# A change to a kernel

A Trainium2 kernel in raw Bass. Each change is traced through the code before it is run; then its result is given, and at the end why.

## The inputs

From the reference program:

~~~python
kernel_name = 'mk_metaformer_d1_conv_nchw256_r2_ce81ca'
~~~

The reference program's inputs, by name, type and shape:

~~~text
x: float32 [4, 128, 32, 32]
L0_conv_offset_w: float32 [27, 128, 3, 3]
L0_conv_offset_b: float32 [27]
L0_conv_dcn_w: float32 [128, 128, 3, 3]
L0_ffn_W_gat: float32 [128, 16]
L0_ffn_att_src: float32 [4, 4]
L0_ffn_att_dst: float32 [4, 4]
L0_ffn_b_gat: float32 [16]
L0_ffn_ln_gamma: float32 [16]
L0_ffn_ln_beta: float32 [16]
L0_ffn_W1: float32 [4, 128, 256]
L0_ffn_b1: float32 [4, 256]
L0_ffn_W2: float32 [4, 256, 128]
L0_ffn_b2: float32 [4, 128]
L0_ffn_edge_index: int32 [2, 524288]
~~~

## The kernel

This version passes the check below. Parts that the changes do not touch are left out, as marked.

~~~python
from contextlib import ExitStack
import concourse.bass as bass
from concourse import mybir
P = 128
ALU = mybir.AluOpType
ACT = mybir.ActivationFunctionType
AX = mybir.AxisListType
F32 = mybir.dt.float32
BF16 = mybir.dt.bfloat16
I32 = mybir.dt.int32
RMAX = bass.bass_isa.ReduceOp.max
class Steps:
# ... lines 13 to 19 left out
def metaformer(nc, x, offw, offb, dcnw, wgat, att_s, att_d, b_gat, ln_g, ln_b, w1, b1, w2, b2, edges, out,
               general_always=False):
    B, C, H, W = x.shape
# ... lines 23 to 26 left out
    K = 9
# ... lines 28 to 32 left out
    EC = edges.shape[1] // P
    EPS_C, EPS_T = 1e-6, 1e-5
    SEG = 256
    NSEG = EC // SEG
    CAP = 56
    PCAP = 16
    PICKED = 104
    OWN = 56
    REST = 96
    SUB = 10
    NSUB = NT // 4
    PC = SUB * NSUB
# ... lines 45 to 47 left out
    assert PC == OWN + REST // 4 and EC % SEG == 0 and NSEG * 2 == NT and M == LO * LO and NE == 4
    with ExitStack() as ctx:
# ... lines 50 to 57 left out
        lo_rows = nc.dram_tensor("lo_rows", [PC, P], BF16)
# ... lines 59 to 61 left out
        PH, PW = H + 2, W + 2
# ... lines 63 to 66 left out
        def late(shape):
# ... lines 68 to 71 left out
            assert late_at[0] <= B * PH * PW
# ... lines 73 to 76 left out
        arena = sb("arena", [P, 2 * EC + 2 * K * 4 * C])
        cell = arena[:, 2 * EC:].rearrange("p (u k c f) -> p u k c f", u=2, k=K, c=4)
        YI = TB * NE * C
        CELLS = 2 * EC
        assert CELLS == 2 * YI
        n_flat = n_tok[:, :, :].rearrange("p t c -> p (t c)")
        y_img = [flat.rearrange("p (i e c) -> p i e c", i=TB, e=NE) for flat in
                 (n_flat, arena[:, 0:YI], arena[:, YI:2 * YI], arena[:, CELLS:CELLS + YI])]
# ... lines 85 to 87 left out
        t_norm.append(arena[:, CELLS + YI:CELLS + YI + HW].rearrange("p (i c) -> p i c", i=TB))
        AFTER = CELLS + YI + HW
        NSC, NST = 6912, 2 * K * C
        scratch = sb("scratch", [P, NSC])
        samp = scratch[:, NSC - NST:].rearrange("p (u k c) -> p u k c", u=2, k=K)
        ident = sb("ident", [P, P])
# ... lines 94 to 106 left out
        CODES = PARTS * P
        GROUPS = NT // PARTS
        iota_i = arena[:, CELLS:CELLS + CODES].bitcast(I32)
        att_products = arena[:, CELLS + CODES:CELLS + CODES + HE]
        RING = 4
        edge_ring = scratch[:, 2048:2048 + RING * 2 * SEG].bitcast(I32).rearrange("p (r s e) -> p r s e", r=RING, s=2)
# ... lines 113 to 119 left out
        dve_gate = sb("dve_gate", [P, 64])
# ... lines 121 to 131 left out
        pairs1 = sb("pairs1", [P, NSEG * PCAP])
        pairs2 = sb("pairs2", [P, PICKED + 8])
        lost = sb("lost", [P, 2])
        pk_i = sb("pk_i", [P, 6, PC], I32)
        pk_src = sb("pk_src", [P, PC], I32)
        pk_row = sb("pk_row", [P, PC])
        pk_lo = sb("pk_lo", [P, PC], BF16)
        pk_lo_f = sb("pk_lo_f", [P, OWN])
        lo_digits = sb("lo_digits", [P // 2, P], BF16)
        pk_code = sb("pk_code", [P, PC])
        pk_hi = sb("pk_hi", [P, PC])
        pk_group = sb("pk_group", [P, PC])
        pk_void = sb("pk_void", [P, PC])
        pk_bound = sb("pk_bound", [P, 2, PC])
        pk_out = sb("pk_out", [P, 2, PC])
# ... lines 147 to 169 left out
        val = scratch[:, PAIRS:PAIRS + 2 * SUB * VAL].rearrange("p (u c v) -> p u c v", u=2, v=VAL)
        hi_hot = scratch[:, PAIRS + 2 * SUB * VAL:PAIRS + 2 * SUB * (VAL + NT)].rearrange("p (u c i) -> p u c i", u=2, i=NT)
        assert VAL + NT <= P // 2
        NR = 10
        code_hot = arena[:, AFTER:AFTER + NR * CODES].rearrange("p (r l) -> p r l", r=NR)
        assert SUB % NR == 0
        SPREAD = PAIRS + 2 * SUB * (VAL + NT)
        spread = scratch[:, SPREAD:SPREAD + NR * GROUPS * VAL].rearrange("p (r i v) -> p r i v", r=NR, i=GROUPS)
        GROUP = SPREAD + NR * GROUPS * VAL
        group_hot = scratch[:, GROUP:GROUP + 2 * SUB * GROUPS].rearrange("p (u c i) -> p u c i", u=2, i=GROUPS)
        assert GROUP + 2 * SUB * GROUPS <= 6656
        hid = scratch[:, 0:2048].rearrange("p (f t) -> p f t", f=4)
        wins_flat = scratch[:, PAIRS:PAIRS + NT * NE * NE]
        lost_to = scratch[:, PAIRS + NT * NE * NE:PAIRS + NT * NE * (NE + 2)].rearrange("p (n i e) -> p n i e", n=2, i=NT)
        sums = late([P, NT, VAL])
        dn = late([P, 6, NT, HEADS])
        DGROUPS = [(0, 4), (4, 8), (8, SUB)]
        score = late([P, NT, NE])
        gate = late([P, NT, NE])
        cmp = scratch[:, 6656:6912].rearrange("p (n i) -> p n i", n=8)
        general_i = sb("general_i", [P, 1], I32)
        GC = 8
        g_edge = sb("g_edge", [P, 2, GC], I32)
        g_int = sb("g_int", [P, 2, GC], I32)
        g_lohi = sb("g_lohi", [P, 2, GC])
        beta_mean = sb("beta_mean", [P, NE])
        act_gate = sb("act_gate", [P, 4])
        off_sb = arena[:, 0:NT * NOFF].rearrange("p (t c) -> p t c", c=NOFF)
        TK = NT * K
        OROWS = 8
        NCH = H // OROWS
        col_sums = scratch[:, NSC - 2 * OROWS * W - NOFF:NSC - NOFF].rearrange("p (u f) -> p u f", u=2)
        add_taps = scratch[:, NSC - NOFF:NSC]
        (py, px, cy, cx, hy0, hy1, hx0, hx1, mask) = (
            arena[:, NT * NOFF + n * TK:NT * NOFF + (n + 1) * TK].rearrange("p (t k) -> p t k", k=K) for n in range(9))
        (cy_i, cx_i, by_i, bx_i) = (
            arena[:, NT * NOFF + (9 + n) * TK:NT * NOFF + (10 + n) * TK].bitcast(I32).rearrange("p (t k) -> p t k", k=K)
            for n in range(4))
        at = AFTER + NR * CODES
# ... lines 209 to 225 stand in the diff
            bounds = []
            for k, z in ((c0 + BLOCK, 4.5), (c0 + 1, -4.5)):
                rank = k * (1.0 - 1.0 / (9.0 * k) + z / (3.0 * k ** 0.5)) ** 3
                bounds.append(min(max(int((1.0 - rank / 64.0) * GROUPS), 0), GROUPS - 1))
            return bounds[0], bounds[1] + 1
        def step_window(s):
            bounds = [window(c) for c in range(s * SUB, (s + 1) * SUB)]
            return min(b[0] for b in bounds), max(b[1] for b in bounds)
        CORNERS = 12
        BY_ACT = 7
        QUARTER = [range(0, 2), range(2, 5), range(5, 7), range(7, SUB)]
        banks = [ctx.enter_context(nc.psum_tensor(f"bank{n}", [P, 512], F32)) for n in range(8)]
        x_in = [sem(f"x_in{b}") for b in range(B)]
        w_in, offw_in = sem("w_in"), sem("offw_in")
        ident_ready, ring_ready, pad_ready, add_ready = (sem(n) for n in ("ident_ready", "ring_ready", "pad_ready",
                                                                          "add_ready"))
        cols_done, cols_copied = sem("cols_done"), sem("cols_copied")
        e_in = [sem(f"e_in{r}") for r in range(RING)]
        pool_step = sem("pool_step")
        x_turned, x_copied = sem("x_turned"), sem("x_copied")
        var_ready, root_done = sem("var_ready"), sem("root_done")
        general_known = sem("general_known")
        g_rows_in = [[sem(f"general_{n}_in{u}") for n in ("src", "dst")] for u in range(2)]
        (g_step, g_free, g_edges_in, g_idx, g_lg, g_ex, g_spread, g_used, g_sums, g_gate) = (
            sem("general_" + n) for n in ("step", "free", "edges_in", "idx", "lg", "ex", "spread", "used", "sums",
                                          "gate"))
        normed, n_turned, n_copied = sem("normed"), sem("n_turned"), sem("n_copied")
        cells_out = [sem(f"cells_out{b}") for b in range(B)]
        off_done, off_read, mask_done = sem("off_done"), sem("off_read"), sem("mask_done")
        dve = sem("dve")
        sampled = sem("sampled")
# ... lines 257 to 266 left out
        picked, rest_in, rest_picked, rest_out = (sem(n) for n in ("picked", "rest_in", "rest_picked", "rest_out"))
        lost_ready, lost_done = sem("lost_ready"), sem("lost_done")
# ... lines 269 to 271 left out
        lo_out, lo_in, lo_ready, dst_done = sem("lo_out"), [sem(f"lo_in{u}") for u in range(2)], sem("lo_ready"), sem("dst_done")
        spread_ready, spread_used = sem("spread_ready"), sem("spread_used")
# ... lines 274 to 284 left out
                  (b2_sb[:, :, :], b2.partition_broadcast(P))]
        PARAMS += [(small[:, n, :], v.partition_broadcast(P)) for n, v in enumerate(
            (att_s.rearrange("h e -> (h e)"), att_d.rearrange("h e -> (h e)"), b_gat, ln_g, ln_b))]
        @block.sync
        def _(sp):
            for b in range(B):
                sp.dma_start(chan[:, b * HW:(b + 1) * HW], x[b].rearrange("c h w -> c (h w)")).then_inc(x_in[b], 16)
            sp.wait_ge(pad_ready, 1)
            sp.dma_start(offw_sb[:, :, 0:NOFF], offw).then_inc(offw_in, 16)
            for dst, src in PARAMS:
                sp.dma_start(dst, src).then_inc(w_in, 16)
            for b in range(B):
                sp.wait_ge(normed, b + 1)
                n = b * TB
                sp.dma_start(cells[b][:, 0:C].rearrange("(i p) c -> p i c", p=P), n_tok[:, n:n + TB, :]).then_inc(cells_out[b], 16)
                sp.dma_start(cells[b][P - W:HW - W, C:2 * C].rearrange("(i p) c -> p i c", p=P), n_tok[:, n + 1:n + TB, :])\
                    .then_inc(cells_out[b], 16)
                sp.dma_start(cells[b][0:P - W, C:2 * C], n_tok[W:P, n, :]).then_inc(cells_out[b], 16)
            def segment(it):
                if it >= RING:
                    sp.wait_ge(hot_ready, it - RING + 1)
                for s in range(2):
                    sp.dma_start(edge_ring[:, it % RING, s, :],
                                 edges[s].rearrange("(p e) -> p e", p=P)[:, it * SEG:(it + 1) * SEG]).then_inc(e_in[it % RING], 16)
            def rows(b):
                sp.wait_ge(rows_ready, b + 1)
                i = slice(b * TB, (b + 1) * TB)
                r = slice(b * HW, (b + 1) * HW)
                sp.dma_start(src_rows[r, :].rearrange("(i p) c -> p i c", p=P), trow[:, i, :]).then_inc(rows_out, 16)
                sp.dma_start(dst_rows[r, :].rearrange("(i p) c -> p i c", p=P), a_dst[:, i, :]).then_inc(rows_out, 16)
            for it in range(NSEG):
# ... lines 316 to 323 stand in the diff
                    .then_inc(lo_in[p % 2], 16)
            early = OWN // SUB
            sp.wait_ge(digits_copied, 1)
# ... lines 327 to 349 stand in the diff
                digits_in(p)
            sp.wait_ge(general_known, 1)
            general = sp.value_load(general_i[0:1, 0:1], min_val=0, max_val=1)
            with sp.If(general == 1):
                with sp.Fori(0, EC // GC) as it:
                    sp.wait_ge(g_free, it + 1)
                    for s in range(2):
                        sp.dma_start(g_edge[:, s, :], edges[s].rearrange("(p e) -> p e", p=P)[:, bass.ds(it * GC, GC)])\
                            .then_inc(g_edges_in, 16)
            for g in range(NT // 4):
                sp.wait_ge(res_copied, g + 1)
                b, h = divmod(g, TB // 4)
                sp.dma_start(out[b].rearrange("c h w -> c (h w)")[:, h * 512:(h + 1) * 512],
                             chan[:, g * 512:(g + 1) * 512]).then_inc(res_out, 16)
            sp.wait_ge(res_out, 16 * (NT // 4))
        @block.gpsimd
        def _(pool):
            st = Steps(pool_step)
            st.add(nc.gpsimd.memset(ident[:, :], 0.0))
            pool.wait_ge(pool_step, st.now())
            nc.gpsimd.affine_select(out=ident[:, :], in_=ident[:, :], compare_op=ALU.not_equal, fill=1.0,
                                    base=0, pattern=[[-1, P]], channel_multiplier=1).then_inc(ident_ready, 1)
            nc.gpsimd.memset(ringed[:, :, ::PH - 1, :], 0.0)
            nc.gpsimd.memset(ringed[:, :, 1:PH - 1, ::PW - 1], 0.0).then_inc(ring_ready, 1)
            st.add(nc.gpsimd.memset(last_row[:, :], 1.0))
            pool.wait_ge(pool_step, st.now())
            st.add(nc.gpsimd.affine_select(out=last_row[:, :], in_=last_row[:, :], compare_op=ALU.is_ge, fill=0.0,
                                           base=-(P - 1), pattern=[[0, P]], channel_multiplier=1))
            st.add(nc.gpsimd.iota(iota_i[:, :], [[1, CODES]], base=0, channel_multiplier=0))
            st.add(nc.gpsimd.iota(part_i[:, 0:1], [[0, 1]], base=0, channel_multiplier=1))
            st.add(nc.gpsimd.iota(by_i, [[0, B], [P // W, TB], [1, 3], [0, 3]], base=-1, channel_multiplier=0))
            st.add(nc.gpsimd.iota(bx_i, [[0, NT], [0, 3], [1, 3]], base=-1, channel_multiplier=0))
            st.add(nc.gpsimd.iota(lanes[:, :, :], [[4, LO // 4], [1, 4]], base=0, channel_multiplier=0,
                                  allow_small_or_imprecise_dtypes=True))
            assert st.n == POOL_CONST, st.n
            for c in range(0, PC, BLOCK):
                lo, hi = window(c)
                nc.gpsimd.memset(pk_bound[:, 0, c:c + BLOCK], float(lo))
                ins = nc.gpsimd.memset(pk_bound[:, 1, c:c + BLOCK], float(hi - 1))
            ins.then_inc(bounds_ready, 1)
            for t in range(NT):
                u = t % 2
                if t % TB == 0:
                    pool.wait_ge(cells_out[t // TB], 48)
                    pool.wait_ge(sampled, t // TB + 1)
                for g in range(3):
                    if t >= 2:
                        pool.wait_ge(turned, 3 * (t - 2) + g + 1)
                    for k in range(3 * g, 3 * g + 3):
                        nc.gpsimd.indirect_dma_start(
                            cell[:, u, k, :, :].rearrange("p c f -> p (c f)"), None, squares[t // TB],
                            bass.IndirectOffsetOnAxis(ap=idx_i[:, t, k:k + 1], axis=0))\
                            .then_inc(cells_in[3 * u + g], 16)
            pool.wait_ge(amax_ready, 1)
            nc.gpsimd.partition_all_reduce(amax[:, :], amax_p[:, :], P, RMAX).then_inc(amax_done, 1)
            pool.wait_ge(rows_out, 32 * B)
            for p in range(NSUB):
                u = p % GOT
                if p == 0:
                    pool.wait_ge(pair_idx_ready, 1)
                if p * SUB < OWN <= (p + 1) * SUB - 1:
                    pool.wait_ge(pair_idx_ready, 2)
                if p >= GOT:
# ... lines 413 to 418 stand in the diff
            pool.wait_ge(lost_ready, 1)
            nc.gpsimd.partition_all_reduce(lost_all[:, :], lost[:, 0:1], P, RMAX).then_inc(lost_done, 1)
            pool.wait_ge(general_known, 1)
            general = pool.value_load(general_i[0:1, 0:1], min_val=0, max_val=1)
            with pool.If(general == 1):
                nc.gpsimd.memset(pool_gate[:, 0:2], 0.0).then_inc(g_gate, 1)
                with pool.Fori(0, EC // GC // 2) as it:
                    for u in range(2):
                        pool.wait_ge(g_idx, 2 * it + u + 1)
                        pool.wait_ge(g_gate, 2 * it + u + 1)
                        nc.gpsimd.tensor_tensor(pool_gate[:, 0:1], ident[:, 0:1], ident[:, 1:2], ALU.add).then_inc(g_gate, 1)
                        for c in range(GC):
                            nc.gpsimd.indirect_dma_start(
                                src_got[:, 0, c, :], None, src_rows[:, :],
                                bass.IndirectOffsetOnAxis(ap=src_idx[:, 0, c:c + 1], axis=0)).then_inc(g_rows_in[u][0], 16)
                            nc.gpsimd.indirect_dma_start(
                                dst_got[:, 0, c, :], None, dst_rows[:, :],
                                bass.IndirectOffsetOnAxis(ap=dst_idx[:, 0, c:c + 1], axis=0)).then_inc(g_rows_in[u][1], 16)
            pool.wait_ge(gates_ready, 1)
            for g in range(NT // 4):
                for t in range(4 * g, 4 * g + 2):
                    ins = nc.gpsimd.tensor_scalar(y_of(t)[:, 1, :], y_of(t)[:, 1, :], gate[:, t, 1:2], None, ALU.mult)
                ins.then_inc(second_weighed, 1)
        @block.tensor
        def _(pe):
            pe.wait_ge(ident_ready, 1)
            for b in range(B):
                pe.wait_ge(x_in[b], 16)
                for h in range(2):
                    g = 2 * b + h
                    if g >= 2:
                        pe.wait_ge(x_copied, g - 1)
                    for q in range(4):
                        t = 4 * g + q
                        mm = nc.tensor.transpose(banks[6 + g % 2][:, q * P:(q + 1) * P], chan[:, t * P:(t + 1) * P], ident[:, :])
# ... lines 454 to 465 left out
            for b in range(B):
                pe.wait_ge(normed, b + 1)
                for h in range(2):
# ... lines 469 to 471 left out
                    for q in range(4):
                        mm = nc.tensor.transpose(banks[2 + g % 2][:, q * P:(q + 1) * P], n_tok[:, 4 * g + q, :], ident[:, :])
                    mm.then_inc(n_turned, 1)
                pe.wait_ge(n_copied, 2 * b + 2)
                for j in range(NCH):
# ... lines 477 to 479 left out
                    for ki in range(3):
                        at = (b * PH + j * OROWS + ki) * PW
                        mm = nc.tensor.matmul(banks[m % 2][0:96, 0:OROWS * PW],
                                              offw_sb[:, 3 * ki:3 * ki + 3, :].rearrange("p k c -> p (k c)"),
                                              padded[:, at:at + OROWS * PW], start=(ki == 0), stop=(ki == 2))
# ... lines 485 to 490 left out
            def turn(m):
# ... lines 492 to 494 left out
                for j in range(3):
                    for c in range(4):
                        mm = nc.tensor.matmul(banks[m % 2][:, j * P:(j + 1) * P], cell[:, t % 2, 3 * g + j, c, :], ident[:, :],
# ... lines 498 to 526 left out
            def turn_tokens(b, h, bank):
                for q in range(4):
                    mm = nc.tensor.transpose(banks[bank][:, q * P:(q + 1) * P], t_norm[b][:, 4 * h + q, :], ident[:, :])
# ... lines 530 to 537 left out
            def up(n, f):
                s, e = divmod(n, NE)
                pe.wait_ge(t_copied, s + 1)
                if n >= 1:
                    pe.wait_ge(hid_ready, NF * (n - 1) + f + 1)
                nc.tensor.matmul(banks[4 + f][:, :], w1_sb[:, e, f * P:(f + 1) * P], chan[:, s * 512:(s + 1) * 512],
                                 start=True, stop=True).then_inc(up_done, 1)
            def down(n):
                e = n % NE
                pe.wait_ge(hid_ready, NF * n + NF)
                if n >= 1:
                    pe.wait_ge(y_ready, n)
                for q in range(4):
                    for f in range(NF):
                        mm = nc.tensor.matmul(banks[6][:, q * C:(q + 1) * C],
                                              hid[:, (n % 2) * NF + f, q * P:(q + 1) * P], w2_sb[:, e, f, :],
                                              start=(f == 0), stop=(f == NF - 1))
                mm.then_inc(down_done, 1)
            pe.wait_ge(w_att_ready, 1)
            for m in range(3 * NT):
# ... lines 558 to 563 left out
                if n >= 0 and f < NF:
                    up(n, f)
                if n >= 1 and f == NF:
                    down(n - 1)
# ... lines 568 to 579 left out
            n0 = (3 * NT - FIRST_UP) // 3 - 1
            assert (3 * NT - FIRST_UP) % 3 == 0 and n0 == 20
            down(n0)
            pe.wait_ge(pair_idx_ready, 1)
            pe.wait_ge(conv_read, NT - 1)
            early = OWN // SUB * SUB
            nc.tensor.transpose(banks[2][0:early, 0:P], pk_lo_f[:, 0:early], ident[:, :]).then_inc(digits_turned, 1)
            up(n0 + 1, 0)
            up(n0 + 1, 1)
# ... lines 589 to 598 left out
            mm.then_inc(spread_used, NR)
            down(n0 + 1)
            up(n0 + 2, 0)
            up(n0 + 2, 1)
            pe.wait_ge(hist_copied, 1)
            hv = hist_sb[:, :].rearrange("l (i h) -> l h i", h=2)
            for h in range(2):
                nc.tensor.matmul(banks[7][:, ROW:ROW + NT], fold[:, h, :], hv[:, h, :], start=(h == 0), stop=(h == 1))
            pe.wait_ge(rows_ready, B)
            nc.tensor.matmul(banks[7][:, 0:ROW], last_row[:, :], trow[:, NT - 1, :], start=True, stop=True)\
                .then_inc(last_done, 1)
            def dst_logits(p):
                pe.wait_ge(lo_ready, p + 1)
                if p == 0:
                    pe.wait_ge(last_read, 1)
                else:
                    pe.wait_ge(pair_lg, p)
                lo, hi = step_window(p)
                i0, n = NT // GROUPS * lo, NT // GROUPS * (hi - lo) * HEADS
                for g, (c0, c1) in enumerate(DGROUPS):
                    for c in range(c0, c1):
                        at = (c - c0) * P
                        mm = nc.tensor.matmul(banks[(2, 3, 7)[g]][:, at:at + n], lo_turned[:, p % 2, c, :],
                                              a_dst_heads[:, :, i0:i0 + n // HEADS], start=True, stop=True)
                    mm.then_inc(dst_done, 1)
            def add_pairs(s, u, e, last=False):
                for col in QUARTER[e]:
                    pe.wait_ge(spread_ready, SUB * s + col + 1)
                    r = (s * SUB + col) % NR
                    lo, hi = window(s * SUB + col)
                    for q in range(PARTS):
                        mm = nc.tensor.matmul(sum_part[q][:, lo * VAL:hi * VAL], code_hot[:, r, q * P:(q + 1) * P],
                                              spread[:, r, 0:hi - lo, :], start=False, stop=(last and col == SUB - 1))
                    mm.then_inc(sums_done if last and col == SUB - 1 else spread_used, 1)
            down(n0 + 2)
            up(n0 + 3, 0)
# ... lines 635 to 644 stand in the diff
                    dst_logits(p + 1)
                if n < UNITS:
                    up(n, 0)
                    up(n, 1)
                for e in range(NE):
                    if e == 3 and n < UNITS:
                        down(n)
                    add_pairs(p, p % 2, e, last=(p == NSUB - 1))
            pe.wait_ge(general_known, 1)
            general = pe.value_load(general_i[0:1, 0:1], min_val=0, max_val=1)
            with pe.If(general == 1):
                for h in range(2):
                    mm = nc.tensor.matmul(sum_part[h], zero_f[:, 0:P], zero_f[:, 0:half], start=True, stop=False)
                mm.then_inc(g_used, NR)
                with pe.Fori(0, EC // GC) as it:
                    for col in range(GC):
                        pe.wait_ge(g_spread, GC * it + col + 1)
                        for q in range(PARTS):
                            mm = nc.tensor.matmul(sum_part[q], code_hot[:, col % NR, q * P:(q + 1) * P],
                                                  spread[:, col % NR, :, :], start=False, stop=False)
                        mm.then_inc(g_used, 1)
                for h in range(2):
                    mm = nc.tensor.matmul(sum_part[h], zero_f[:, 0:P], zero_f[:, 0:half], start=False, stop=True)
                mm.then_inc(g_sums, 1)
            for g in range(NT // 4):
                pe.wait_ge(res_ready, g + 1)
                if g >= 2:
                    pe.wait_ge(res_copied, g - 1)
                pe.wait_ge(outputs_weighed, g + 1)
                pe.wait_ge(second_weighed, g + 1)
                for q in range(4):
                    t = 4 * g + q
                    parts = [x_tok[:, t, :], y_of(t)[:, 0, :], y_of(t)[:, 1, :]]
                    for n, part in enumerate(parts):
                        mm = nc.tensor.matmul(banks[4 + g % 2][:, q * P:(q + 1) * P], part, ident[:, :],
# ... lines 680 to 682 left out
        def _(ac):
# ... lines 684 to 698 left out
            def columns(b, chunks):
                for j in chunks:
# ... lines 701 to 704 left out
                    for kj in range(3):
                        rows = slice(32 * kj, 32 * kj + 32)
                        ins = nc.scalar.copy(col_sums[rows, m % 2, :].rearrange("p (y x) -> p y x", x=W),
                                             banks[m % 2][rows, 0:OROWS * PW].rearrange("p (y x) -> p y x", x=PW)
# ... lines 709 to 771 left out
            n0 = 20
            hidden(n0, 1)
            ac.wait_ge(digits_turned, 1)
            early = OWN // SUB * SUB
# ... lines 776 to 787 left out
            for n in range(n0 + 1, PAIR_UNIT):
# ... lines 789 to 791 left out
            for p in range(NSUB):
                if PAIR_UNIT + p < UNITS:
                    hidden(PAIR_UNIT + p, 0)
                    hidden(PAIR_UNIT + p, 1)
                if p < NSUB - 1:
# ... lines 797 to 806 left out
            nc.scalar.sqrt(warm[:, 0:1], ident[:, 0:1])
            root(cmp[:, 1, :], 2 * B + 1)
            nc.scalar.activation(warm[:, 1:2], ident[:, 0:1], ACT.Exp)
# ... lines 810 to 826 left out
        def _(ve):
            st = Steps(dve)
            V = nc.vector
            def done(ins):
                st.add(ins)
                ve.wait_ge(dve, st.now())
# ... lines 833 to 850 left out
            V.memset(lost[:, :], 0.0)
            V.memset(fold[:, :, :], 0.0)
            done(V.memset(dve_gate[:, :], 0.0))
            ve.wait_ge(ident_ready, 1)
            for h in range(2):
                V.tensor_tensor(fold[:, h, h * LO:(h + 1) * LO], ident[:, 0:LO], ident[:, LO:P], ALU.add)
            done(V.tensor_tensor(add_taps, ident[:, 0:NOFF], ident[:, 32:32 + NOFF], ALU.add))
            V.tensor_tensor(add_taps, add_taps, ident[:, 64:64 + NOFF], ALU.add).then_inc(add_ready, 1)
# ... lines 859 to 877 left out
            def sampling(b):
# ... lines 879 to 919 left out
                V.tensor_copy(act_gate[:, 2:3], ident[:, 0:1]).then_inc(sampled, 1)
# ... lines 921 to 927 left out
            V.tensor_copy(act_gate[:, 3:4], ident[:, 0:1]).then_inc(w_att_ready, 1)
# ... lines 929 to 962 left out
            def outputs(n):
                s, e = divmod(n, NE)
                ve.wait_ge(down_done, n + 1)
                V.tensor_tensor(y_img[s // 2][:, (s % 2) * 4:(s % 2) * 4 + 4, e, :],
                                banks[6][:, :].rearrange("p (q c) -> p q c", q=4),
                                b2_sb[:, e, :].unsqueeze(1).to_broadcast([P, 4, C]), ALU.add).then_inc(y_ready, 1)
# ... lines 969 to 975 left out
            def token_rows(b, bank):
# ... lines 977 to 984 left out
                V.tensor_copy(act_gate[:, 1:2], ident[:, 0:1]).then_inc(rows_ready, 1)
                V.tensor_copy(act_gate[:, 3:4], ident[:, 0:1]).then_inc(proj_read, 1)
# ... lines 987 to 1000 left out
            def unpack_kept(it):
# ... lines 1002 to 1004 left out
                V.tensor_tensor(lost[:, 0:1], lost[:, 0:1], kept[:, CAP:CAP + 1], ALU.max)
                V.scalar_tensor_tensor(out=lost[:, 1:2], in0=kept[:, PCAP:PCAP + 1], scalar=float(M) + 0.5,
                                       in1=lost[:, 1:2], op0=ALU.is_gt, op1=ALU.max)
                V.tensor_copy(pairs1[:, it * PCAP:(it + 1) * PCAP], kept[:, 0:PCAP])
# ... lines 1009 to 1015 left out
            def pick_pairs(tops, left, r0, n, last):
                for r in range(r0 // 8, (r0 + n) // 8):
                    top = tops[:, 8 * r:8 * r + 8]
                    done(V.max(top, left))
                    done(V.match_replace(left, top, left, 0.0))
                if last:
                    done(V.max(tops[:, r0 + n:r0 + n + 8], left))
            def turn_keys():
                key, row = turned_keys
                done(V.tensor_scalar(key, pairs1[:, :], -1.0, None, ALU.add))
                V.tensor_scalar(row, key, 12, None, ALU.arith_shift_right)
                done(V.tensor_scalar(key, key, M - 1, None, ALU.bitwise_and))
                done(V.scalar_tensor_tensor(out=pairs1[:, :], in0=key, scalar=float(M), in1=row, op0=ALU.mult, op1=ALU.add))
                done(V.scalar_tensor_tensor(out=pairs1[:, :], in0=row, scalar=0.5, in1=pairs1[:, :],
                                            op0=ALU.is_gt, op1=ALU.mult))
            def unpack(c0, c1):
                c = slice(c0, c1)
                V.tensor_scalar(pk_void[:, c], pairs2[:, c], 0.5, 64.0, ALU.is_lt, ALU.mult)
                done(V.tensor_copy(pk_i[:, 0, c], pairs2[:, c]))
                V.tensor_scalar(pk_i[:, 1, c], pk_i[:, 0, c], M - 1, None, ALU.bitwise_and)
                done(V.tensor_scalar(pk_i[:, 2, c], pk_i[:, 0, c], 12, None, ALU.arith_shift_right))
                V.tensor_scalar(pk_i[:, 3, c], pk_i[:, 2, c], P - 1, None, ALU.bitwise_and)
                V.tensor_scalar(pk_i[:, 4, c], pk_i[:, 2, c], CODES - 1, None, ALU.bitwise_and)
                V.tensor_scalar(pk_i[:, 5, c], pk_i[:, 2, c], 8, None, ALU.arith_shift_right)
                V.tensor_scalar(pk_src[:, c], pk_i[:, 1, c], -1.0, float(M - 1), ALU.mult, ALU.add)
                done(V.tensor_scalar(pk_i[:, 0, c], pk_i[:, 2, c], 7, None, ALU.arith_shift_right))
                if c0 == 0:
                    V.tensor_copy(pk_lo_f[:, c], pk_i[:, 3, c])
                done(V.tensor_copy(pk_lo[:, c], pk_i[:, 3, c]))
                V.tensor_copy(act_gate[:, 2:3], ident[:, 0:1]).then_inc(pair_idx_ready, 1)
                V.tensor_copy(pk_code[:, c], pk_i[:, 4, c])
                V.tensor_tensor(pk_group[:, c], pk_i[:, 5, c], pk_void[:, c], ALU.add)
                V.tensor_tensor(pk_hi[:, c], pk_i[:, 0, c], pk_void[:, c], ALU.add)
                ve.wait_ge(bounds_ready, 1)
                V.tensor_tensor(pk_out[:, 0, c], pk_i[:, 5, c], pk_bound[:, 0, c], ALU.is_lt)
                done(V.tensor_tensor(pk_out[:, 1, c], pk_i[:, 5, c], pk_bound[:, 1, c], ALU.is_gt))
                done(V.tensor_tensor(pk_out[:, 0, c], pk_out[:, 0, c], pk_out[:, 1, c], ALU.max))
                done(V.scalar_tensor_tensor(out=pk_out[:, 0, c], in0=pk_void[:, c], scalar=0.5, in1=pk_out[:, 0, c],
                                            op0=ALU.is_lt, op1=ALU.mult))
                done(V.tensor_reduce(lost_out[:, 0:1], pk_out[:, 0, c], AX.X, ALU.max))
                done(V.tensor_tensor(lost[:, 0:1], lost[:, 0:1], lost_out[:, 0:1], ALU.max))
# ... lines 1057 to 1085 left out
            def dst_sums(s, u):
                lo, hi = step_window(s)
                i0, i1 = NT // GROUPS * lo, NT // GROUPS * hi
                w = i1 - i0
                for g, (c0, c1) in enumerate(DGROUPS):
                    ve.wait_ge(dst_done, len(DGROUPS) * s + g + 1)
                    n = c1 - c0
                    got = banks[(2, 3, 7)[g]][:, 0:n * P].rearrange("p (c f) -> p c f", c=n)[:, :, 0:HEADS * w]
                    done(V.tensor_tensor(dst_part[:, 0:n, :, 0:w], got.rearrange("p c (h i) -> p c h i", i=w),
                                         hi_hot[:, u, c0:c1, i0:i1].unsqueeze(2).to_broadcast([P, n, HEADS, w]), ALU.mult))
                    done(V.tensor_reduce(dst_got[:, u, c0:c1, :], dst_part[:, 0:n, :, 0:w], AX.X, ALU.add))
# ... lines 1097 to 1099 left out
            def turned_digits(s):
                ve.wait_ge(lo_in[s % 2], 16 * (s // 2 + 1))
                V.tensor_scalar(lo_turned[:, s % 2, :, :].rearrange("p c n -> p (c n)"), lo_all[:, s % 2, :], part_f[:, 0:1],
                                None, ALU.is_equal).then_inc(lo_ready, 1)
            def weighted(s, u):
                ve.wait_ge(pair_ex, s + 1)
                done(messages(u, src_got[:, s % GOT, :, :], SUB))
                V.tensor_copy(act_gate[:, 1:2], ident[:, 0:1]).then_inc(pair_used, 1)
            def spreads(s, u, e):
                for col in QUARTER[e]:
                    ve.wait_ge(spread_used, SUB * s + col + 1)
# ... lines 1111 to 1143 left out
            for m in range(3 * NT):
# ... lines 1145 to 1147 left out
                if m == 0:
                    sampling(3)
                if j == 0:
                    keep(CAP // 8)
                    unpack_kept(it)
                    if it >= 1:
                        add_counts(it - 1)
                if j == 1:
                    done(V.tensor_copy(kept_lohi[:, :, :, :], kept_i[:, 1:3, :].unsqueeze(3).to_broadcast([P, 2, CAP, 4])))
                    hot(0)
                if j == 2:
                    if it > 0:
                        residual(2 * it - 1)
                    hot(1)
                if b >= 0 and m % 24 == 2:
                    token_scale(b)
                if j == 5:
                    residual(2 * it)
                if b >= 0 and m % 24 == 5:
                    token_norm(b, TB)
                if b >= 0 and m % 24 == 20:
                    token_rows(b, 7)
                if it + 1 < NSEG:
                    if j == 3:
                        edge_keys(it + 1)
                        keep(0)
                        keep(1)
                    if j == 4:
                        keep(2)
                        keep(3)
                        keep(4)
                    if j == 5:
# ... lines 1180 to 1196 stand in the diff
            V.tensor_copy(hist_sb[0:LO, :], hist_acc[0:LO, 0:LO])
            V.tensor_copy(hist_sb[LO:P, :], hist_acc[LO:P, LO:2 * LO]).then_inc(hist_copied, 1)
            outputs(n0 - 1)
            residual(NT - 1)
            token_scale(B - 1)
            hots(0, 0)
            token_inverse(B - 1)
            i = slice((B - 1) * TB, NT)
            V.scalar_tensor_tensor(out=shift[:, i], in0=mean[:, i], scalar=-1.0, in1=rstd[:, i],
# ... lines 1206 to 1235 stand in the diff
                u = p % 2
                spreads(p, u, 0)
                if p < NSUB - 1:
                    hots(p + 1, 1 - u)
                    dst_sums(p + 1, 1 - u)
# ... lines 1241 to 1247 stand in the diff
                    weighted(p + 1, 1 - u)
                if p < NSUB - 2:
# ... lines 1250 to 1263 stand in the diff
            ve.wait_ge(general_known, 1)
            general = ve.value_load(general_i[0:1, 0:1], min_val=0, max_val=1)
            with ve.If(general == 1):
                V.tensor_copy(big, rows4)
                V.tensor_copy(act_gate[:, 1:2], ident[:, 0:1]).then_inc(g_free, 1)
                V.tensor_copy(act_gate[:, 2:3], ident[:, 0:1]).then_inc(g_step, 1)
                G_STEPS = 5
                with ve.Fori(0, EC // GC // 2) as it:
                    for u in range(2):
                        gs = Steps(g_step)
                        gs.base = (2 * it + u) * G_STEPS + 1
                        def step(ins):
                            gs.add(ins)
                            ve.wait_ge(g_step, gs.now())
                        ve.wait_ge(g_step, gs.now())
                        ve.wait_ge(g_edges_in, 64 * it + 32 * u + 32)
                        V.tensor_scalar(src_idx[:, 0, 0:GC], g_edge[:, 0, :], float(M - 1), None, ALU.min)
                        V.tensor_scalar(dst_idx[:, 0, 0:GC], g_edge[:, 1, :], float(M - 1), None, ALU.min).then_inc(g_idx, 1)
                        V.tensor_scalar(g_int[:, 0, :], g_edge[:, 1, :], CODES - 1, None, ALU.bitwise_and)
                        step(V.tensor_scalar(g_int[:, 1, :], g_edge[:, 1, :], 8, None, ALU.arith_shift_right))
                        step(V.tensor_copy(g_lohi[:, :, :], g_int[:, :, :]))
                        V.tensor_scalar(dve_gate[0:1, 0:1], iota_f[0:1, 0:1], 0.0, None, ALU.add).then_inc(g_free, 1)
                        ve.wait_ge(g_used, GC * (2 * it + u) + NR)
                        one_hots(group_hot[:, 0, 0:GC, :], g_lohi[:, 1, :], GC, 0, GROUPS)
                        for n in range(2):
                            ve.wait_ge(g_rows_in[u][n], 16 * GC * (it + 1))
                        exponents(step, src_got[:, 0, 0:GC, :], dst_got[:, 0, 0:GC, :], GC).then_inc(g_lg, 1)
                        ve.wait_ge(g_ex, 2 * it + u + 1)
                        step(messages(0, src_got[:, 0, 0:GC, :], GC))
                        for col in range(GC):
                            if col >= NR:
                                ve.wait_ge(g_used, GC * (2 * it + u) + col + 1)
                            spread_column(0, col, g_lohi[:, 0, col:col + 1]).then_inc(g_spread, 1)
                        assert gs.n == G_STEPS, gs.n
# ... lines 1298 to 1352 left out
            V.tensor_copy(act_gate[:, 2:3], ident[:, 0:1]).then_inc(gates_ready, 1)
# ... lines 1354 to 1384 left out
~~~

## The check

Each version is built for the chip and then run in the instruction-level simulator with its race detector on. The run must end, and the outputs must be finite and agree with the reference within bounds. A version can fail by a data race, a semaphore race, a deadlock, NaN or inf, wrong values, a read of memory that it has not written, or a refusal by the build. The simulator fills memory that was never written with NaN and refuses most reads of bytes that still belong to an earlier tile.

## Change 1, to the kernel above

~~~diff
--- before.py
+++ after.py
@@ -209,17 +209,16 @@
         bigf = arena[:, at:at + NT * VAL]
         big = bigf[:, :].rearrange("p (i h f) -> p i h f", h=HEADS, f=NE + 1)
         at += NT * VAL
-        rest = arena[0:32, at:at + 4 * (PICKED - OWN)]
-        at += 4 * (PICKED - OWN)
-        rest_top = arena[0:32, at:at + REST + 8]
-        at += REST + 8
+        rest = scratch[0:32, 4096:4096 + 4 * (PICKED - OWN)]
+        rest_top = scratch[0:32, 4096 + 4 * (PICKED - OWN):4096 + 4 * (PICKED - OWN) + REST + 8]
         dst_part = arena[:, at:at + 4 * NT * HEADS].rearrange("p (c h i) -> p c h i", c=4, i=NT)
         turned_keys = [scratch[:, 4096 + n * SEG:4096 + (n + 1) * SEG].bitcast(I32) for n in range(2)]
         POOL_CONST = 8
         UNITS = NE * NSUB
-        PAIR_UNIT = 25
+        PAIR_UNIT = 24
         FIRST_UP = 33
         HIST_SLOTS = {3: (0, 14), 4: (14, CAP // 2)}
+        LEAD = 17
         BLOCK = 5
         def window(c):
             c0 = c // BLOCK * BLOCK
@@ -316,8 +315,11 @@
                 if it in (10, 14):
                     rows((it - 10) // 4)
                 segment(it)
-            for b in range(2, B):
-                rows(b)
+            rows(2)
+            sp.wait_ge(picked, 1)
+            for q in range(4):
+                n = PICKED - OWN
+                sp.dma_start(rest[:, q * n:(q + 1) * n], pairs2[32 * q:32 * q + 32, OWN:PICKED]).then_inc(rest_in, 16)
             def digits_in(p):
                 sp.dma_start(lo_all[:, p % 2, :],
                              lo_rows[p * SUB:(p + 1) * SUB].rearrange("c p -> (c p)").partition_broadcast(P))\
@@ -327,23 +329,16 @@
             sp.dma_start(lo_rows[0:early * SUB], lo_digits[0:early * SUB, :]).then_inc(lo_out, 16)
             sp.wait_ge(lo_out, 16)
             digits_in(0)
+            rows(3)
             digits_in(1)
-            sp.wait_ge(picked, 1)
-            for q in range(4):
-                n = PICKED - OWN
-                sp.dma_start(rest[:, q * n:(q + 1) * n], pairs2[32 * q:32 * q + 32, OWN:PICKED]).then_inc(rest_in, 16)
-            sp.wait_ge(lo_ready, 1)
-            digits_in(2)
             sp.wait_ge(rest_picked, 1)
             for q in range(4):
                 n = REST // 4
                 sp.dma_start(pairs2[32 * q:32 * q + 32, OWN:PC], rest_top[:, q * n:(q + 1) * n]).then_inc(rest_out, 16)
-            sp.wait_ge(lo_ready, 2)
-            digits_in(3)
             sp.wait_ge(pair_idx_ready, 2)
             sp.dma_start(lo_rows[early * SUB:PC].rearrange("c p -> p c"), pk_lo[:, early * SUB:PC],
                          allow_slow_non_contiguous=True).then_inc(lo_out, 16)
-            for p in range(4, NSUB):
+            for p in range(2, NSUB):
                 if p == early:
                     sp.wait_ge(lo_out, 32)
                 sp.wait_ge(lo_ready, p - 1)
@@ -413,6 +408,8 @@
                     pool.wait_ge(pair_used, p - GOT + 1)
                 for c in range(SUB):
                     j = p * SUB + c
+                    if j >= LEAD:
+                        pool.wait_ge(spread_used, NR + j - LEAD + 1)
                     nc.gpsimd.indirect_dma_start(
                         src_got[:, u, c, :], None, src_rows[:, :],
                         bass.IndirectOffsetOnAxis(ap=pk_src[:, j:j + 1], axis=0)).then_inc(pair_in[u], 16)
@@ -635,10 +632,7 @@
             up(n0 + 3, 1)
             dst_logits(0)
             down(n0 + 3)
-            up(n0 + 4, 0)
-            up(n0 + 4, 1)
-            down(n0 + 4)
-            assert n0 + 5 == PAIR_UNIT
+            assert n0 + 4 == PAIR_UNIT
             for p in range(NSUB):
                 n = PAIR_UNIT + p
                 if p < NSUB - 1:
@@ -1180,17 +1174,21 @@
                         keep(5)
                         keep(6)
                 else:
+                    if j == 2:
+                        turn_keys()
                     if j == 3:
-                        turn_keys()
-                        pick_pairs(pairs2, pairs1[:, :], 0, 8, False)
+                        pick_pairs(pairs2, pairs1[:, :], 0, 32, False)
                     if j == 4:
-                        pick_pairs(pairs2, pairs1[:, :], 8, 24, False)
+                        pick_pairs(pairs2, pairs1[:, :], 32, 32, False)
                     if j == 5:
-                        pick_pairs(pairs2, pairs1[:, :], 32, OWN - 32, False)
+                        pick_pairs(pairs2, pairs1[:, :], 64, PICKED - 64, True)
                 n, late_out = divmod(m - FIRST_UP - 8, 3)
                 if n >= 0 and late_out == 0:
                     outputs(n)
             n0 = 20
+            V.tensor_scalar(lost[:, 0:1], lost[:, 0:1], lost[:, 1:2], None, ALU.max)
+            done(V.tensor_copy(dve_gate[:, 1:2], ident[:, 0:1]))
+            V.tensor_tensor(lost[:, 0:1], lost[:, 0:1], pairs2[:, PICKED:PICKED + 1], ALU.max).then_inc(picked, 1)
             unpack(0, OWN)
             add_counts(NSEG - 1)
             ve.wait_ge(hist_read, NSEG)
@@ -1206,30 +1204,29 @@
                                    op0=ALU.mult, op1=ALU.mult).then_inc(shift_ready, 1)
             token_norm(B - 1, 4)
             outputs(n0)
-            pick_pairs(pairs2, pairs1[:, :], OWN, 16, False)
+            ve.wait_ge(rest_in, 64)
+            pick_pairs(rest_top, rest, 0, 40, False)
             token_rows(B - 1, 3)
             V.tensor_reduce(amax_p[:, :], trow[:, :, 0:HEADS].rearrange("p i h -> p h i"), AX.X, ALU.max)\
                 .then_inc(amax_ready, 1)
             V.tensor_copy(a_dst_heads[:, :, :], a_dst[:, :, :].rearrange("p i h -> p h i"))
+            turned_digits(0)
+            pick_pairs(rest_top, rest, 40, 16, False)
             outputs(n0 + 1)
-            turned_digits(0)
-            pick_pairs(pairs2, pairs1[:, :], OWN + 16, PICKED - OWN - 16, True)
-            V.tensor_scalar(lost[:, 0:1], lost[:, 0:1], lost[:, 1:2], None, ALU.max)
-            done(V.tensor_copy(dve_gate[:, 1:2], ident[:, 0:1]))
-            V.tensor_tensor(lost[:, 0:1], lost[:, 0:1], pairs2[:, PICKED:PICKED + 1], ALU.max).then_inc(picked, 1)
             ve.wait_ge(last_done, 1)
             V.tensor_copy(count[:, :], banks[7][:, ROW:ROW + NT])
             V.tensor_copy(last_tok[:, :], banks[7][:, 0:ROW]).then_inc(last_read, 1)
+            pick_pairs(rest_top, rest, 56, 40, True)
+            done(V.tensor_tensor(lost[0:32, 0:1], lost[0:32, 0:1], rest_top[:, REST:REST + 1], ALU.max))
+            V.tensor_copy(act_gate[:, 1:2], ident[:, 0:1]).then_inc(rest_picked, 1)
             outputs(n0 + 2)
             turned_digits(1)
-            ve.wait_ge(rest_in, 64)
-            pick_pairs(rest_top, rest, 0, 40, False)
-            outputs(n0 + 3)
+            dst_sums(0, 0)
+            ve.wait_ge(rest_out, 64)
+            unpack(OWN, PC)
+            V.tensor_scalar(lost[:, 0:1], lost[:, 0:1], 1.0 if general_always else 0.0, None, ALU.add)\
+                .then_inc(lost_ready, 1)
             ve.wait_ge(amax_done, 1)
-            dst_sums(0, 0)
-            pick_pairs(rest_top, rest, 40, 56, True)
-            done(V.tensor_tensor(lost[0:32, 0:1], lost[0:32, 0:1], rest_top[:, REST:REST + 1], ALU.max))
-            V.tensor_copy(act_gate[:, 1:2], ident[:, 0:1]).then_inc(rest_picked, 1)
             logits(0, 0)
             weighted(0, 0)
             for p in range(NSUB):
@@ -1241,7 +1238,7 @@
                 spreads(p, u, 1)
                 if p < NSUB - 1:
                     logits(p + 1, 1 - u)
-                if PAIR_UNIT + p <= UNITS:
+                if 0 < p and PAIR_UNIT + p <= UNITS:
                     outputs(PAIR_UNIT + p - 1)
                 spreads(p, u, 2)
                 if p < NSUB - 1:
@@ -1250,14 +1247,12 @@
                     turned_digits(p + 2)
                 spreads(p, u, 3)
                 if p == 0:
-                    ve.wait_ge(rest_out, 64)
-                    unpack(OWN, PC)
-                    V.tensor_scalar(lost[:, 0:1], lost[:, 0:1], 1.0 if general_always else 0.0, None, ALU.add)\
-                        .then_inc(lost_ready, 1)
+                    outputs(n0 + 3)
                 if p == 1:
                     own_logits()
                 if p == 6:
                     own_rows()
+            outputs(UNITS - 1)
             ve.wait_ge(lost_done, 1)
             V.tensor_scalar(general_i[:, :], lost_all[:, :], 0.5, None, ALU.is_gt).then_inc(general_known, 1)
             ve.wait_ge(sums_done, 1)
~~~

### Trace

1. Hunks, in order.
 - `rest` and `rest_top` move from `arena` to `scratch[0:32, 4096:4392]`, and `dst_part` slides down. `PAIR_UNIT` goes 25 to 24, and `LEAD = 17` is new.
 - SP: `rest_in` DMAs now follow `rows(2)`, and `rows(3)` sits between `digits_in(0)` and `digits_in(1)`. The digits loop starts at 2.
 - Pool: a `spread_used` wait per gather from j = 17.
 - PE: unit `n0 + 4` leaves the prologue.
 - DVE loop: `turn_keys` moves to j == 2, and all 104 picks happen inside the loop.
 - DVE tail: `picked`, the rest picks and `unpack(OWN, PC)` come before `logits(0, 0)`.
 - DVE pair loop: outputs are skipped at p = 0, `outputs(n0+3)` ends p = 0, and `outputs(UNITS-1)` follows the loop.

2. Bytes of `rest`. 4 * 48 = 192 columns give 4096..4288, and `rest_top` has 104, giving 4288..4392. `turned_keys` is 4096..4608 and `edge_ring` ends at 4096. With C = 128, `samp` starts at 6912 - 2304 = 4608. If PAIRS = 2048 and VAL = 20, which fits the assert against 6656, `spread` is 3088..6288 and its rows 3 and 4 cover the new place. Can a spread write hit `rest_top` while SP still copies it out? `ve.wait_ge(rest_out, 64)` stands before `unpack(OWN, PC)`, and `spreads(0, ...)` comes later. Can the inbound DMA hit live keys? Each `turn_keys` step that reads a key is in `done`, and `picked` is raised after every pick. Both ends are ordered.

3. `dst_part`. AFTER = 8192 + 4096 + 1024 = 13312; `code_hot` adds 2560, giving 15872; `bigf` adds 640, giving 16512; `dst_part` needs 512, ending at 17024. The arena holds 8192 + 9216 = 17408. The range begins where `bigf` ends. The old cells there were read by the convolution long before `dst_sums(0, 0)`.

4. `turn_keys` at j == 2 in the last segment. It reads `pairs1`, whose last slice is written by `unpack_kept(it)` at j == 0. Is there a completion wait between? `done(V.tensor_copy(kept_lohi...))` at j == 1 waits on a later DVE instruction of the strict FIFO. That closes it.

5. Picks. The ranges are 0..32, 32..64 and 64..104, and the last `V.max` writes 104..112 of a 112-wide tile. Rest: 0..40, 40..56, 56..96, then 96..104 of 104. All are multiples of 8 and the same totals as before. `lost` is folded, a `done` follows, then `pairs2[:, 104]` is folded with `picked`. `unpack(0, OWN)` updates `lost` only after several `done`s, so nothing is lost.

6. `pairs2[:, 56:80]` is overwritten by the `rest_out` DMAs. Apart from DVE's own picks, each in `done` before `picked`, its readers are the `rest_in` DMAs, and DVE waits `rest_in` 64 before the picks that lead to `rest_picked`. SP waits for that before writing. Ordered.

7. SP against DVE, as a possible cycle. `rows(2)` needs `rows_ready` 3, raised in the loop at m = 92 if b counts as its guard suggests. SP then waits `picked`, then `digits_copied` (PE transposes after `pair_idx_ready` 1), then issues `digits_in(0)`. `rows(3)` needs `rows_ready` 4, and `token_rows(B-1, 3)` follows only `rest_in` 64, already issued. `turned_digits(0)` needs only `digits_in(0)`. `turned_digits(1)` needs `digits_in(1)`, which follows `rows(3)`. SP then waits `rest_picked`, raised before `turned_digits(1)`. No cycle. `rows_out` still totals 128.

8. Digits loop from 2. The removed waits were `lo_ready` 1 and 2 before blocks 2 and 3; the loop's `lo_ready, p - 1` gives 1 at p = 2 and 2 at p = 3. At p = 5 it waits `lo_out` 32, and the second `lo_out` DMA is issued before the loop. That DMA writes rows 50..79, while blocks 2 to 4 read rows 20..49. `lo_in[0]` gets its second 16 only after `turned_digits(0)` consumed the first, so its wait is not blurred. `pair_idx_ready` 2 comes before DVE's `turned_digits(2)`.

9. Units. PE's prologue ends with `down(23)`, which needs `y_ready` 23, that is `outputs(22)`. DVE issues `outputs(n0 + 2)` before `dst_sums(0, 0)`, and `down(22)` precedes `dst_logits(0)`. At p = 0 PE runs `up(24)`, quarters 0 to 2, then `down(24)`, which needs `y_ready` 24 from `outputs(23)`. DVE issues that after `spreads(0, 0, 3)`; those spreads wait for at most `spread_used` 10, the initial NR. No cycle.

10. Middle and last trips. At p = 1 DVE's `outputs(24)` waits `down_done` 25, issued at PE's p = 0. DVE's last column of p = 1 needs `spread_used` 20, which follows `down(24)`. At p = 7 `outputs(30)` lets `down(31)` run, and `outputs(31)` follows the loop. All 32 units run once.

11. Pool's new wait. j = 17 wants `spread_used` 10 + 17 - 17 + 1 = 11, and j = 19 wants 13. DVE's `logits(1, 1)` needs all gathers of step 1, hence columns 0..2 consumed. DVE has already issued quarters 0 and 1, columns 0..4, and PE consumes them before its `down(24)`. At step p the need is columns up to 10p + 2, the same pattern. The last, j = 79, wants 73, below the final count. No column past those two quarters is involved, so no loop forms. Only PE increments `spread_used`.

12. `dst_logits(0)` writes banks 2, 3 and 7. `last_read` follows `token_rows(B-1, 3)` and the bank 7 copies on DVE, and bank 2 is covered through `digits_copied`, `lo_in` and `lo_ready`. `dst_logits(1)` waits `pair_lg` 1.

13. Unprinted points. `lo_all` is now filled before `rows_ready` 4, where `rows(3)` formerly stood first; its declaration is left out, so any alias cannot be judged. ACT's lines around `range(n0 + 1, PAIR_UNIT)` are left out too. With units 21..23 there and 24 + p in the loop, `hidden` covers every unit.

14. Weighing. No printed line shows a fault. The riskiest new access is the `rest` pair laid over `spread` and `turned_keys`; `ve.wait_ge(rest_out, 64)` and `sp.wait_ge(picked, 1)` close its ends. The next risk is Pool's `LEAD` wait, which leaves two columns of slack in each step. The forecast is that the version passes.

Verdict before the run: it passes the check (chance of passing: 80 in 100).

### Result

The version passed the check. It also gave the right result on a Trainium2 chip.

## Why change 1 passed

A near version failed with a data race:

~~~text
RaceCondition: Single-core race (core 0)
WRITE(arena) without proper synchronization with prior op READ(arena) which is PE instruction #2262, but this WRITE is only synchronized with PE instructions through #2211. The current op is SDMA packets on HWDGE queue of SP (qSPDynamicHW) engines 0,1,2,3,4,5,6,7,8,9,10,11,12,13,14,15 (#67 on engine 0).
Prior Instruction I-4507 :  PE Matmult out=[dt.float32@bank1_set+128:[[512, 128], [1, 128]]] in=[dt.float32@ident_set:[[128, 128], [1, 128]], dt.float32@arena_set+16512:[[17408, 128], [1, 128]]] start_tensor_calc=False stop_tensor_calc=False is_transpose=True tile_size=(128, 128) tile_position=(0, 0) 
[cut]
~~~

From that version to this one:

~~~diff
--- before.py
+++ after.py
@@ -210,8 +210,6 @@
         big = bigf[:, :].rearrange("p (i h f) -> p i h f", h=HEADS, f=NE + 1)
         at += NT * VAL
-        rest = arena[0:32, at:at + 4 * (PICKED - OWN)]
-        at += 4 * (PICKED - OWN)
-        rest_top = arena[0:32, at:at + REST + 8]
-        at += REST + 8
+        rest = scratch[0:32, 4096:4096 + 4 * (PICKED - OWN)]
+        rest_top = scratch[0:32, 4096 + 4 * (PICKED - OWN):4096 + 4 * (PICKED - OWN) + REST + 8]
         dst_part = arena[:, at:at + 4 * NT * HEADS].rearrange("p (c h i) -> p c h i", c=4, i=NT)
         turned_keys = [scratch[:, 4096 + n * SEG:4096 + (n + 1) * SEG].bitcast(I32) for n in range(2)]
@@ -1255,4 +1253,5 @@
                 if p == 6:
                     own_rows()
+            outputs(UNITS - 1)
             ve.wait_ge(lost_done, 1)
             V.tensor_scalar(general_i[:, :], lost_all[:, :], 0.5, None, ALU.is_gt).then_inc(general_known, 1)
~~~

The easiest place to break was the early `rest_in` DMA. In the version before the change, SP issued it after `sp.wait_ge(digits_copied, 1)` and a late `picked`. `digits_turned` comes from a PE transpose placed after the convolution loop, so those waits also covered PE's reads of `cell`. Change 1 issues the DMA before `digits_copied`, after `sp.wait_ge(picked, 1)`, and `picked` is now raised right after the DVE loop. No DVE wait before `picked` covers PE's last cell reads, so `picked` does not stand for them.

The near version kept `rest` in `arena`. From the code its start is 13312 + 2560 + 640 = 16512. The message names a PE read at `arena_set+16512` and a WRITE by SP's queue, synchronized with PE only through #2211 while the read is #2262. In `cell`, 16512 = 8192 + 4608 + 3712, which is u = 1, k = 7, c = 1: likely one of the last odd tokens.

`rest = scratch[0:32, 4096:...]` removes that pair. Columns 4096..4392 lie below `samp` (4608) and above `edge_ring` (ends 4096). They overlap `turned_keys`, whose accesses DVE has completed before `picked`. `ve.wait_ge(rest_out, 64)` keeps the later `spread` writes off `rest_top`. The deciding rule, from code and message, is that a write needs a wait covering every earlier reader of its bytes on another engine.

The trace in hindsight. The forecast was right. Step 2 decided it: the new range 4096..4392, `picked` at one end and `rest_out` at the other. It did not say that the early DMA made the old `arena` place unsafe; step 3 met those old cells only for `dst_part`. Step 7 is false in "`token_rows(B-1, 3)` follows only `rest_in` 64": `outputs(n0)` also stands before it and waits `down_done` 21. Its no-cycle finding survives, as PE issues `down(n0)` before its `pair_idx_ready` wait. Step 2 is also false in "Each `turn_keys` step that reads a key is in `done`": `V.tensor_scalar(row, key, 12, None, ALU.arith_shift_right)` reads `key` outside any `done`, and the `done` of the next instruction covers it, so both ends stay ordered. Step 2 assumed PAIRS = 2048. Step 7's m = 92 and step 13 rested on left-out lines; the pass settles the `lo_all` doubt in the checker for this run.

To carry over. When a DMA into reused memory is issued earlier, list every engine that last read those bytes and check that the waits still standing before it cover each one, not only the producer of the data.
